# A change to a kernel

A Trainium2 kernel in raw Bass. Each change is traced through the code before it is run; then its result is given, and at the end why.

## The inputs

From the reference program:

~~~python
kernel_name = 'mk_conv_preact_d1_conv_nhwc768_9e1717'
_drawn_inputs = setup_inputs
def setup_inputs(seed: int = 0):
    np.random.seed(seed)
    _w = jnp.asarray
    def _rec_inputs():
        import jax
        import jax.numpy as jnp
        _gk = jax.random.key(seed)
        x = -0.0001538 + 1 * jax.random.normal(jax.random.fold_in(_gk, 1), (8, 32, 32, 768), jnp.float32)
        return x
    x = _rec_inputs()
    def _L0_conv_setup():
        import jax, jax.numpy as jnp
        import numpy as np
        B, Hs, Ws, DIM = (8, 32, 32, 768)
        NH, HD = (12, 64)
        def get_rel_pos(size, rel_pos):
            coords = jnp.arange(size)[:, None] - jnp.arange(size)[None, :] + (size - 1)
            return rel_pos[coords]
        key = jax.random.key(seed)
        ks = jax.random.split(key, 7)
        inv = 1.0 / np.sqrt(DIM)
        return {'x': jax.random.normal(ks[0], (B, Hs, Ws, DIM), jnp.float32), 'qkv_w': jax.random.normal(ks[1], (3 * DIM, DIM), jnp.float32) * inv, 'qkv_b': jax.random.normal(ks[2], (3 * DIM,), jnp.float32) * 0.02, 'proj_w': jax.random.normal(ks[3], (DIM, DIM), jnp.float32) * inv, 'proj_b': jax.random.normal(ks[4], (DIM,), jnp.float32) * 0.02, 'rel_pos_h': jax.random.normal(ks[5], (2 * Hs - 1, HD), jnp.float32) * 0.02, 'rel_pos_w': jax.random.normal(ks[6], (2 * Ws - 1, HD), jnp.float32) * 0.02}
    _L0_conv_all = _L0_conv_setup()
    _L0_conv_in = {k: v for k, v in _L0_conv_all.items() if k in ('qkv_w', 'qkv_b', 'proj_w', 'proj_b', 'rel_pos_h', 'rel_pos_w', )}
    del _L0_conv_all
    return {
        "x": x,
        "L0_conv_qkv_w": _L0_conv_in["qkv_w"],
        "L0_conv_qkv_b": _L0_conv_in["qkv_b"],
        "L0_conv_proj_w": _L0_conv_in["proj_w"],
        "L0_conv_proj_b": _L0_conv_in["proj_b"],
        "L0_conv_rel_pos_h": _L0_conv_in["rel_pos_h"],
        "L0_conv_rel_pos_w": _L0_conv_in["rel_pos_w"],
    }
def setup_inputs(seed=0):
    import zlib
    import numpy as np
    out = dict(_drawn_inputs(seed))
    spreads = {}
    factors = {'L0_conv_qkv_b': 2.739,
     'L0_conv_proj_b': 2.841,
     'L0_conv_rel_pos_h': 3.294,
     'L0_conv_rel_pos_w': 2.838}
    for name, (base, spread) in spreads.items():
        noise = np.random.default_rng([zlib.crc32(name.encode()), seed]).standard_normal(out[name].shape)
        drawn = base * np.exp(spread * noise) if base else spread * noise
        out[name] = jnp.asarray(drawn.astype(out[name].dtype))
    for name, factor in factors.items():
        out[name] = (out[name] * factor).astype(out[name].dtype)
    return out
~~~

## The kernel

This version passes the check below. Parts that the changes do not touch are left out, as marked.

~~~python
from contextlib import ExitStack
import numpy as np
import concourse.bass as bass
from concourse import mybir
F32 = mybir.dt.float32
F32R = mybir.dt.float32r
ACT = mybir.ActivationFunctionType
ALU = mybir.AluOpType
AX_X = mybir.AxisListType.X
P = 128
B, HS, WS, C = 8, 32, 32, 768
T = HS * WS
HALF = T // 2
QUAD = P // 4
NH, D = 12, 64
NPAIR = NH // 2
NIT = B * NPAIR
CB = C // P
KB = T // P
# ... lines 20 to 24 left out
def positive(value):
    return not isinstance(value, int) or value > 0
def words(ap):
    return ap.bitcast(F32)
def project_qkv(nc, x_t, w_t, bias_cols, group_mean, qk_hi, qk_lo, v_rows):
    QK = 2 * CB
    VN = C // 2
    VG = 2 * (HALF // P)
    NG = QK + VG
    BANKS, SLOTS = 5, 4
    with ExitStack() as ctx:
        sb = lambda name, shape, dt: ctx.enter_context(nc.sbuf_tensor(name, shape, dt))
        sem = lambda name: ctx.enter_context(nc.semaphore(name))
# ... lines 38 to 58 left out
        ps = ctx.enter_context(nc.psum_tensor("ps_qkv", [P, BANKS, HALF], F32))
# ... lines 60 to 63 left out
        w_hi_done = sem("w_hi_done")
# ... lines 65 to 84 left out
        def _(sp):
# ... lines 86 to 101 left out
            def image(i, last):
                for h in range(2):
# ... lines 104 to 117 left out
                    for g in range(VG):
                        sp.wait_ge(v_out, VG + n * VG + g + 1)
                        kb, c = h * (HALF // P) + g // 2, g % 2
                        dst = v_rows[i, c * (NPAIR // 2):(c + 1) * (NPAIR // 2), :, kb, :].rearrange("j p d -> p j d")
# ... lines 122 to 130 left out
        def _(act):
# ... lines 132 to 175 left out
        def _(pool):
# ... lines 177 to 180 left out
        def _(dve):
# ... lines 182 to 188 left out
            def statistics(i):
                base = 1 + i * STEPS
                first = isinstance(i, int) and i == 0
# ... lines 192 to 224 left out
            def image(i, last):
                normalise(2 * i + 1, 1, i)
                for h in range(2):
# ... lines 228 to 230 left out
                    for g in range(QK):
                        s = g % SLOTS
                        first = isinstance(n, int) and n == 0
# ... lines 234 to 256 left out
        def _(pe):
# ... lines 258 to 260 left out
            def image(i, last):
                for h in range(2):
                    n = 2 * i + h
                    pe.wait_ge(x_lo_done, n + 1)
                    for g in range(NG):
# ... lines 266 to 269 left out
                        else:
                            before = g - BANKS - QK if g >= BANKS else g - BANKS
                            pe.wait_ge(v_out, VG + n * VG + before + 1)
                        if g < QK:
                            out = ps[:, g % BANKS, :]
                            cols = slice(g * P, (g + 1) * P)
# ... lines 276 to 280 left out
                        else:
# ... lines 282 to 284 left out
                            cols = slice(2 * C + c * VN, 2 * C + (c + 1) * VN)
                            for k in range(CB):
                                a = [(x_hi, w_hi), (x_hi, w_lo), (x_lo, w_hi)]
                                for j, (x, w) in enumerate(a):
                                    last_mm = nc.tensor.matmul(out, x[:, h, k, toks], w[:, k, cols],
                                                               start=(k == 0 and j == 0), stop=(k == CB - 1 and j == 2))
                        last_mm.then_inc(group_done, 1)
                        first = isinstance(n, int) and n == 0
                        if h == 0 and not last and g == (QK + 5 if first else QK - 2):
                            group_average(gmean_ps, part_mean, moments[:, :], i + 1)
                        if h == 0 and not last and g == (QK + 7 if first else QK + 2):
# ... lines 296 to 298 left out
            group_average(gvar_ps, part_var, spread[:, 0:2], 0)
            pe.wait_ge(q_lo_done, 3)
            image(0, False)
# ... lines 302 to 315 stand in the diff
        sem = lambda name: ctx.enter_context(nc.semaphore(name))
        two = lambda name, shape, dt: [sb(f"{name}{i}", shape, dt) for i in range(2)]
        q_pair = [sb(f"q_pair{i}", [P, 2, T], F32R) for i in range(3)]
        k_crossed = two("k_crossed", [P, 2, T], F32R)
        q_biased = two("q_biased", [P, 2, T], F32R)
        k_biased = two("k_biased", [P, 2, T], F32R)
        q_max, k_max = ([shared[:, (2 * a + s) * 2 * T:(2 * a + s + 1) * 2 * T].rearrange("p (e t) -> p e t", e=2)
                         for s in range(2)] for a in range(2))
        q_local = two("q_local", [P, NVAR, HALF], F32R)
        k_local = sb("k_local", [P, 2 * P], F32R)
        v = two("v", [P, KB, P], F32)
        table_hi = sb("table_hi", [P, P], F32R)
# ... lines 328 to 333 stand in the diff
        den = sb("den", [P, HALF], F32)
        den_cols = sb("den_cols", [P, 2 * T // P], F32)
        rec_cols = sb("rec_cols", [P, 2 * T // P], F32)
        rec = sb("rec", [P, T], F32)
        o = sb("o", [P, T], F32)
        ones = sb("ones", [P, D], F32)
# ... lines 340 to 342 left out
        mx_t = sb("mx_t", [2 * KB, P], F32R)
        ps_s = pb("ps_s", [P, 2, T])
        ps_o = pb("ps_o", [P, T])
# ... lines 346 to 357 stand in the diff
        w_hi_done, w_lo_done = sem("w_hi_done2"), sem("w_lo_done")
        k_copied, q_copied = sem("k_copied"), sem("q_copied")
        tile_done, max_done, max_ready, max_t_ps, max_t_done = (
            sem(n) for n in ("tile_done", "max_done", "max_ready", "max_t_ps", "max_t_done"))
        wp_in = [sem(f"wp_in{i}") for i in range(4)]
        wp_hi_done, wp_lo_done = sem("wp_hi_done"), sem("wp_lo_done")
        s_done, exp_done, pv_done = sem("s_done"), sem("exp_done"), sem("pv_done")
        sums = [sem("sum0"), sem("sum1")]
        den_done, den_out, rec_small, raw_out, o_done = (
            sem(n) for n in ("den_done", "den_out", "rec_small", "raw_out", "o_done"))
        block = ctx.enter_context(nc.Block())
        SCORES = 2 * KB
# ... lines 370 to 390 stand in the diff
            for n in range(3):
                pair(n, n)
            with engine.Fori(0, NIT // 6 - 1) as j:
                for i in range(6):
                    pair(6 * j + 3 + i, (3 + i) % 6)
            for n in range(NIT - 3, NIT):
                pair(n, n % 6)
        def last_in_bank(bank, t):
            return max((i for i in range(t) if BANK[i] == bank), default=None)
        def offs_bank(n, c):
# ... lines 401 to 408 stand in the diff
        def _(sp):
            both = lambda src, n: src[n].rearrange("(e p) t -> p e t", e=2)
            def load_pair(n, u):
                sp.dma_start(words(q_pair[u][own[0], :, :]), both(q_hi_d, n)).then_inc(pair_in, 16)
                sp.dma_start(words(q_pair[u][own[1], :, :]), both(q_lo_d, n)).then_inc(pair_in, 16)
            def load_crossed(n, s):
                sp.dma_start(words(k_crossed[s][own[0], :, :]), both(k_lo_d, n)).then_inc(crossed_in, 16)
                sp.dma_start(words(k_crossed[s][own[1], :, :]), both(k_hi_d, n)).then_inc(crossed_in, 16)
            def load_w_high(n, s):
                sp.wait_ge(w_hi_done, 2 * (n + 1))
# ... lines 419 to 469 stand in the diff
            def load_wp(k):
                sp.dma_start(wp_slots[k % 4], proj_w_t[k * P:(k + 1) * P, :]).then_inc(wp_in[k % 4], 16)
            sp.wait_ge(memsets, 1)
            for a, table in enumerate(rel_tables):
                for e in range(2):
                    sp.dma_start(offs[own[e], 0, a * D:a * D + NREL], table).then_inc(tables_in, 16)
            load_pair(0, 0)
            load_max_operands(0, 0)
            sp.dma_start(raw[w_rows, :], one_hots[HS:]).then_inc(consts_in, 16)
            sp.dma_start(raw[top_rows, :], one_hots[0:HS]).then_inc(consts_in, 16)
            sp.dma_start(rec[w_rows, :], one_hots[HS:]).then_inc(consts_in, 16)
            sp.dma_start(rec[top_rows, :], one_hots[HS:]).then_inc(consts_in, 16)
            sp.dma_start(o[:, 0:2 * P], local_hots).then_inc(consts_in, 16)
            sp.dma_start(ident[:, :], identity).then_inc(consts_in, 16)
# ... lines 484 to 502 stand in the diff
                more = before(n, NIT - 2)
                if positive(SCORES * n):
                    sp.wait_ge(s_done, SCORES * n)
                if more:
                    load_pair(n + 2, (i + 2) % 3)
                if before(n, NIT - 1):
                    load_crossed(n + 1, 1 - s)
                    load_local(n + 1, 1 - s)
                    load_w_high(n + 1, 1 - s)
                    if positive(KB * n):
                        sp.wait_ge(pv_done, KB * n)
                    load_v(n + 1, 1 - s)
                if more:
                    sp.wait_ge(tile_done, TILES * (n + 1))
                    sp.wait_ge(k_copied, n + 1)
# ... lines 518 to 534 stand in the diff
                    for k in range(4, CB):
                        sp.wait_ge(wp_lo_done, k - 3)
                        load_wp(k)
                if before(n, NIT - 1):
                    load_max_rows(n + 1, 1 - s)
            pairs(sp, pair)
            store_o(NIT - 2)
            store_o(NIT - 1)
            sp.wait_ge(o_stored, 16 * NIT)
        @block.gpsimd
        def _(pool):
            nc.gpsimd.memset(offs[:, 0, 0:P], 0.0).then_inc(memsets, 1)
            nc.gpsimd.memset(ones[:, :], 1.0).then_inc(memsets, 1)
            nc.gpsimd.memset(mx[:, :], 0.0).then_inc(memsets, 1)
            def w_low(n, s, e):
# ... lines 550 to 556 stand in the diff
                w_low(0, 0, e)
                pool.wait_ge(w_lo_done, e + 1)
            def pair(n, i):
                if before(n, NIT - 1):
                    if positive(n):
                        for e in range(2):
                            pool.wait_ge(sums[e], (KB - 1) * n)
                    for e in range(2):
                        w_low(n + 1, 1 - i % 2, e)
                        pool.wait_ge(w_lo_done, 2 * (n + 1) + e + 1)
                for kb in range(1, KB):
                    for e in range(2):
                        pool.wait_ge(exp_done, SCORES * n + 2 * kb + e + 1)
                        if kb == 1:
                            if positive(n):
                                pool.wait_ge(den_done, n)
                            nc.gpsimd.tensor_tensor(prob_sum[:, e, :], prob[:, e, 0, :], prob[:, e, 1, :], ALU.add).then_inc(sums[e], 1)
                        else:
                            pool.wait_ge(sums[e], (KB - 1) * n + kb - 1)
                            nc.gpsimd.tensor_tensor(prob_sum[:, e, :], prob_sum[:, e, :], prob[:, e, kb % SLOTS, :],
# ... lines 577 to 579 left out
        def _(act):
            act.wait_ge(tables_in, 16 * 4)
            nc.scalar.activation(table_hi[:, :], offs[:, 0, 0:P], ACT.Identity).then_inc(table_hi_done, 1)
            act.wait_ge(tables_done, 1)
            def copy_offs(n, c):
# ... lines 585 to 594 stand in the diff
                if positive(n):
                    act.wait_ge(o_done, n)
                nc.scalar.activation(raw[:, :], ps_o[:, :], ACT.Identity).then_inc(raw_out, 1)
            def copy_k(n, s):
                act.wait_ge(max_in, MAX_IN * (n + 1))
                if positive(SCORES * (n - 1)):
                    act.wait_ge(s_done, SCORES * (n - 1))
                nc.scalar.activation(k_biased[s][own[0], :, :], words(k_max[s][own[0], :, :]), ACT.Identity).then_inc(k_copied, 1)
            def copy_q(n, s, u):
                act.wait_ge(pair_in, 32 * (n + 1))
                if positive(SCORES * (n - 1)):
# ... lines 606 to 621 stand in the diff
            for s in range(2):
                for e in range(2):
                    nc.scalar.activation(k_max[s][own[1], e, :], raw[own[1], :], ACT.Identity).then_inc(max_hots, 1)
# ... lines 625 to 627 left out
            for c in range(4):
                copy_offs(1, c)
            w_high(1, 1)
            def exp(n, kb, e):
                act.wait_ge(s_done, SCORES * n + 2 * kb + e + 1)
                if positive(KB * n + kb - SLOTS + 1):
# ... lines 634 to 636 left out
                nc.scalar.activation(prob[:, e, kb % SLOTS, :], ps_s[:, e, :], ACT.Exp).then_inc(exp_done, 1)
            def pair(n, i):
# ... lines 639 to 647 stand in the diff
                    if kb == 0 and positive(n):
# ... lines 649 to 656 stand in the diff
                        w_high(n + 2, s)
            pairs(act, pair)
            copy_output(NIT - 1)
        @block.vector
        def _(dve):
            dve.wait_ge(table_hi_done, 1)
            nc.vector.tensor_tensor(table_lo[:, :], offs[:, 0, 0:P], words(table_hi[:, :]), ALU.subtract).then_inc(tables_done, 1)
            def h_low(n, c):
                e, half, bank = c // 2, c % 2, offs_bank(n, c)
# ... lines 666 to 672 stand in the diff
                dve.wait_ge(tile_done, TILES * n + t + 1)
                if t == 0 and positive(n):
                    dve.wait_ge(max_ready, n)
                nc.vector.reduce_max(half_max[:, t:t + 1], aux[:, BANK[t] * HALF:(BANK[t] + 1) * HALF], AX_X).then_inc(max_done, 1)
            def negate_max(n):
                dve.wait_ge(max_done, TILES * (n + 1))
                if positive(n):
# ... lines 680 to 682 left out
                if positive(n):
                    dve.wait_ge(max_first_in, 16 * n)
                    dve.wait_ge(max_rest_in, 16 * (NVAR - 1) * n)
# ... lines 686 to 704 left out
            for c in range(4):
                h_low(1, c)
            for u in range(2 * KB):
                dve.wait_ge(tile_done, 2 * (u + 1))
                nc.vector.reduce_max(half_max[:, 2 * u:2 * u + 2], ps_s[:, u % 2, :].rearrange("p (h t) -> p h t", h=2),
                                     AX_X).then_inc(max_done, 2)
            dve.wait_ge(memsets, MEMSETS)
            negate_max(0)
            def pair(n, i):
                more = before(n, NIT - 2)
                last = isinstance(n, int) and n == NIT - 1
                def tiles(first, end):
                    if before(n, NIT - 1):
                        for t in range(first, end):
# ... lines 719 to 733 stand in the diff
                    negate_max(n + 1)
                if positive(n):
# ... lines 736 to 742 stand in the diff
                        dve.wait_ge(wp_hi_done, k + 1)
                        nc.vector.tensor_tensor(wp_lo[:, k, :], wp_slots[k % 4], words(wp_hi[:, k, :]),
                                                ALU.subtract).then_inc(wp_lo_done, 1)
            pairs(dve, pair)
            dve.wait_ge(den_done, NIT)
            nc.vector.reciprocal(rec[:, :], aux[:, :]).then_inc(last_rec, 1)
            dve.wait_ge(last_rec, 1)
            dve.wait_ge(raw_out, NIT)
            dve.wait_ge(o_stored, 16 * (NIT - 1))
            nc.vector.tensor_tensor(o[:, :], raw[:, :], rec[:, :], ALU.mult).then_inc(o_done, 1)
        @block.tensor
        def _(pe):
            def offsets(n, c, u):
                pe.wait_ge(pair_in, 32 * (n + 1))
                e, half, bank = c // 2, c % 2, offs_bank(n, c)
                cols, at = slice(half * HALF, (half + 1) * HALF), slice(bank * HALF, (bank + 1) * HALF)
                if isinstance(n, int) and n < 2:
                    if 4 * n + c >= 2:
# ... lines 761 to 768 stand in the diff
                e, qb, half = t // (2 * KB), t // 2 % KB, t % 2
                if t == 0:
                    pe.wait_ge(max_in, MAX_IN * (n + 1))
                    pe.wait_ge(w_hi_done, 2 * (n + 1))
                    pe.wait_ge(max_t_done, n)
# ... lines 774 to 785 stand in the diff
                mm.then_inc(tile_done, 1)
            def transpose_max(n):
                pe.wait_ge(max_ready, n + 1)
                nc.tensor.transpose(aux[:, 0:P], mx[:, :], ident[:, :]).then_inc(max_t_ps, 1)
            def local_scores(n, s, kb):
                if kb == 0:
                    pe.wait_ge(local_in, LOCAL_IN * (n + 1))
                    pe.wait_ge(max_first_in, 16 * (n + 1))
                if kb == 2:
                    pe.wait_ge(max_rest_in, 16 * (NVAR - 1) * (n + 1))
                if positive(SCORES * n + 2 * kb):
                    pe.wait_ge(exp_done, SCORES * n + 2 * kb)
                keys = slice(kb % 2 * P, (kb % 2 + 1) * P)
# ... lines 799 to 805 stand in the diff
                if kb == 0 and e == 0:
                    if j == 0:
                        pe.wait_ge(crossed_in, 32 * (n + 1))
# ... lines 809 to 815 stand in the diff
                    cols = slice(half * HALF, (half + 1) * HALF)
                    mm = nc.tensor.matmul(ps_s[:, e, cols], k[:, e, keys], q[:, e, cols], start=False, stop=(j == 1))
                if j == 1:
                    mm.then_inc(s_done, 1)
            def values(n, s, kb):
                pe.wait_ge(exp_done, SCORES * n + 2 * kb + 2)
                if kb == 0:
                    pe.wait_ge(v_in, 16 * (n + 1))
                    if positive(n):
                        pe.wait_ge(raw_out, n)
                for half in range(2):
                    for e in range(2):
                        cols = slice(half * HALF, (half + 1) * HALF)
                        mm = nc.tensor.matmul(ps_o[own[e], cols], v[s][:, kb, own[e]], prob[:, e, kb % SLOTS, cols],
# ... lines 830 to 840 stand in the diff
                    for half in range(2):
                        for e in range(2):
                            cols = slice(half * HALF, (half + 1) * HALF)
                            mm = nc.tensor.matmul(aux[own[e], cols], ones[:, :], prob_sum[:, e, cols], start=True, stop=True)
# ... lines 845 to 851 stand in the diff
            for n in range(2):
                for c in range(4):
                    offsets(n, c, n)
# ... lines 855 to 857 left out
            pe.wait_ge(max_in, MAX_IN)
            pe.wait_ge(w_hi_done, 2)
            for u in range(2 * KB):
                e, qb = u // KB, u % KB
                if u >= 2:
                    pe.wait_ge(max_done, 2 * (u - 1))
                for half in range(2):
                    cols = slice(half * HALF, (half + 1) * HALF)
                    mm = nc.tensor.matmul(ps_s[:, u % 2, cols], q_max[0][:, e, qb * P:(qb + 1) * P], k_max[0][:, e, cols],
                                          start=True, stop=True)
                mm.then_inc(tile_done, 2)
            pe.wait_ge(offs_out, 16)
            pe.wait_ge(h_lo_out, 8)
            transpose_max(0)
            pe.wait_ge(max_done, TILES)
            local_scores(0, 0, 0)
            def step(n, i, kb):
                s = i % 2
                t = FIRST_TILE[kb]
                more = before(n, NIT - 2)
                def fill(place):
                    nonlocal t
                    if before(n, NIT - 1):
                        for at, _ in TILE_AT[kb]:
# ... lines 882 to 889 stand in the diff
                scores(n, i, 0, kb, 0)
                fill(1)
# ... lines 892 to 899 left out
                elif positive(n):
                    values(n - 1, 1 - s, KB - 1)
                if kb == 1 and positive(n):
# ... lines 903 to 913 left out
def project_out(nc, x_t, o_pairs, w_hi, w_lo, v_bias_cols, bias_cols, out_t):
    with ExitStack() as ctx:
        sb = lambda name, shape, dt: ctx.enter_context(nc.sbuf_tensor(name, shape, dt))
        sem = lambda name: ctx.enter_context(nc.semaphore(name))
# ... lines 918 to 924 left out
        ps = ctx.enter_context(nc.psum_tensor("ps_y", [P, CB, HALF], F32))
# ... lines 926 to 933 left out
        def _(sp):
            def load_o(i, h):
                cols = slice(h * HALF, (h + 1) * HALF)
                sp.dma_start(o_raw[:, h], o_pairs[i].rearrange("j p t -> p j t")[:, :, cols]).then_inc(o_in[h], 16)
            def load_x(i, h):
                cols = slice(h * HALF, (h + 1) * HALF)
# ... lines 940 to 963 left out
        def _(act):
# ... lines 965 to 978 left out
        def _(dve):
# ... lines 980 to 1007 left out
        def _(pe):
            def image(i, first):
                for h in range(2):
                    n = 2 * i + h
                    pe.wait_ge(o_lo_done, n + 1)
                    for g in range(CB):
                        if not (first and h == 0):
                            pe.wait_ge(y_done, (n - 1) * CB + g + 1)
                        cols = slice(g * P, (g + 1) * P)
                        for k in range(CB):
                            for j, (w, o) in enumerate(((w_hi, o_hi), (w_hi, o_lo), (w_lo, o_hi))):
                                mm = nc.tensor.matmul(ps[:, g, :], w[:, k, cols], o[:, h, k, :],
                                                      start=(k == 0 and j == 0), stop=(k == CB - 1 and j == 2))
                        mm.then_inc(block_done, 1)
            image(0, True)
            with pe.Fori(1, B) as i:
                image(i, False)
def build(nc, io):
    scratch = lambda name, shape: nc.dram_tensor(name, shape, F32, kind="Internal").ap()
# ... lines 1027 to 1033 stand in the diff
    project_qkv(nc, io["x_t"], io["qkv_w_t"], io["qk_bias"], io["group_mean"],
                [by_image(a) for a in qk_hi], [by_image(a) for a in qk_lo],
                v_d.rearrange("(i j) p k d -> i j p k d", j=NPAIR))
    with ExitStack() as ctx:
# ... lines 1038 to 1044 stand in the diff
    q = np.arange(P) // PER_GROUP
# ... lines 1046 to 1055 stand in the diff
def kernel(x, L0_conv_qkv_w, L0_conv_qkv_b, L0_conv_proj_w, L0_conv_proj_b, L0_conv_rel_pos_h, L0_conv_rel_pos_w):
    import concourse.bacc as bacc
    from concourse.bass_utils import run_bass_kernel_spmd
    cols = lambda v: np.ascontiguousarray(np.asarray(v).reshape(-1, P).T)
    qkv_b = np.asarray(L0_conv_qkv_b)
    arrays = {
        "x_t": np.ascontiguousarray(np.asarray(x).reshape(B, T, C).transpose(0, 2, 1)),
        "qkv_w_t": np.ascontiguousarray(np.asarray(L0_conv_qkv_w).T),
        "proj_w_t": np.ascontiguousarray(np.asarray(L0_conv_proj_w).T),
# ... lines 1065 to 1071 stand in the diff
    nc = bacc.Bacc("TRN2", target_bir_lowering=False, num_devices=1)
    io = {n: nc.dram_tensor(n, a.shape, F32, kind="ExternalInput").ap() for n, a in arrays.items()}
    io["out_t"] = nc.dram_tensor("out_t", (B, C, T), F32, kind="ExternalOutput").ap()
    build(nc, io)
    result = run_bass_kernel_spmd(nc, [arrays], core_ids=[0])
    out = result.results[0]["out_t"]
    return np.ascontiguousarray(out.transpose(0, 2, 1)).reshape(B, HS, WS, C)
~~~

## The check

Each version is built for the chip and then run in the instruction-level simulator with its race detector on. The run must end, and the outputs must be finite and agree with the reference within bounds. A version can fail by a data race, a semaphore race, a deadlock, NaN or inf, wrong values, a read of memory that it has not written, or a refusal by the build. The simulator fills memory that was never written with NaN and refuses most reads of bytes that still belong to an earlier tile.

## Change 1, to the kernel above

~~~diff
--- before.py
+++ after.py
@@ -302,14 +302,13 @@
             with pe.Fori(1, B - 1) as i:
                 image(i, False)
             image(B - 1, True)
-def attend(nc, qk_hi, qk_lo, v_pairs, rel_tables, one_hots, local_hots, identity, h_scratch, w_scratch, den_scratch,
+def attend(nc, qk_hi, qk_lo, v_pairs, rel_tables, one_hots, local_hots, identity, h_scratch, h_shifted, w_scratch, den_scratch,
            rec_scratch, o_pairs, proj_w_t, shared):
     q_hi_d, k_hi_d = qk_hi
     q_lo_d, k_lo_d = qk_lo
     SLOTS = 4
     NVAR = HS // 8
     LOCAL = 17
-    HROWS = 2 * (D + HS - 1)
     with ExitStack() as ctx:
         sb = lambda name, shape, dt: ctx.enter_context(nc.sbuf_tensor(name, shape, dt))
         pb = lambda name, shape: ctx.enter_context(nc.psum_tensor(name, shape, F32))
@@ -328,6 +327,7 @@
         table_lo = sb("table_lo", [P, P], F32R)
         offs = sb("offs", [P, 2, T], F32)
         offs_low = sb("offs_low", [P, 2, T], F32)
+        by_column = lambda rows: rows.rearrange("p e t -> p (e t)").rearrange("p (w e h) -> p e h w", w=WS, e=2)
         prob = sb("prob", [P, 2, SLOTS, T], F32)
         prob_sum = sb("prob_sum", [P, 2, T], F32)
         raw = sb("raw", [P, T], F32)
@@ -346,12 +346,13 @@
         aux = pb("aux", [P, T])
         own = [slice(0, D), slice(D, P)]
         w_rows, top_rows = slice(D, D + WS), slice(D + WS, P)
-        w_raw = offs_low[w_rows, :, :]
+        offs_w, w_raw = by_column(offs[own[1], :, :]), by_column(offs_low[w_rows, :, :])
+        h_stored = [sem("h_stored0"), sem("h_stored1")]
         last_rec = sem("last_rec")
         tables_in, table_hi_done, tables_done = sem("tables_in"), sem("table_hi_done"), sem("tables_done")
         consts_in, max_hots, w_hots, memsets = sem("consts_in"), sem("max_hots"), sem("w_hots"), sem("memsets")
-        pair_in, crossed_in, local_in, max_in, w_in, offs_stored, max_first_in, max_rest_in, v_in, o_stored = (
-            sem(n) for n in ("pair_in", "crossed_in", "local_in", "max_in", "w_in", "offs_stored", "max_first_in",
+        pair_in, crossed_in, local_in, max_in, w_in, w_stored, h_shifted_done, max_first_in, max_rest_in, v_in, o_stored = (
+            sem(n) for n in ("pair_in", "crossed_in", "local_in", "max_in", "w_in", "w_stored", "h_shifted", "max_first_in",
                              "max_rest_in", "v_in", "o_stored"))
         den_stored, den_in, rec_stored, rec_in = (sem(n) for n in ("den_stored", "den_in", "rec_stored", "rec_in"))
         offs_done, offs_out, h_lo_out = sem("offs_done"), sem("offs_out"), sem("h_lo_out")
@@ -370,21 +371,20 @@
         TILES = 2 * 2 * KB
         TILE_AT = (((0, 0), (1, 1), (2, 0), (3, 1), (4, 0)),
                    ((0, 0), (1, 1), (3, 1)),
-                   ((0, 1), (1, 0), (2, 1), (4, 1)),
-                   ((0, 1), (1, 0), (2, 1), (4, 1)),
-                   ((0, 1), (1, 0), (2, 1), (4, 1)),
+                   ((1, 1), (3, 1)),
+                   ((0, 1), (2, 1), (4, 1)),
                    ((0, 1), (1, 0), (2, 1), (3, 0), (4, 1), (4, 0)),
-                   ((0, 0), (0, 1), (1, 0), (2, 1), (3, 0), (4, 1)),
+                   ((0, 1), (0, 0), (1, 1), (2, 0), (3, 1), (4, 0)),
+                   ((0, 1), (0, 0), (1, 1), (2, 0), (3, 1), (4, 0), (4, 1)),
                    ())
-        OFFS_STEP = (1, 2, 3, 4)
-        OFFS_PLACE = (2, 4, 4, 4)
+        OFFS_AT = ((1, 2), (2, 0), (2, 4), (3, 3))
         PER_STEP = [len(at) for at in TILE_AT]
         FIRST_TILE = [sum(PER_STEP[:kb]) for kb in range(KB + 1)]
         BANK = [bank for at in TILE_AT for _, bank in at]
         MEMSETS = 3
         LOCAL_IN = 16 * 4
         MAX_IN = 16 * 3
-        OFFS_STORED = 16 * 6
+        H_SHIFTED = 16 * 4
         wp_slots = [offs[:, 0, 0:C], offs[:, 1, 0:C], offs_low[:, 0, 0:C], offs_low[:, 1, 0:C]]
         wp_hi, wp_lo = (shared[:, i * CB * C:(i + 1) * CB * C].rearrange("p (k n) -> p k n", k=CB) for i in range(2))
         def pairs(engine, pair):
@@ -401,8 +401,6 @@
             return c % 2 if isinstance(n, int) and n < 2 else 0
         def before(n, end):
             return not isinstance(n, int) or n < end
-        def by_column(ap):
-            return ap.rearrange("p (w h) -> p h w", h=HS)
         def by_row(ap):
             return ap.rearrange("p (h w) -> p h w", w=WS)
         @block.sync
@@ -419,51 +417,43 @@
                 sp.dma_start(words(q_biased[s][top_rows, :, :]), words(q_max[s][w_rows, :, :])).then_inc(w_in, 16)
             def load_v(n, s):
                 sp.dma_start(v[s][:, :, :], v_pairs[n]).then_inc(v_in, 16)
-            def store_offs(n, s, e):
+            def store_h(n, s, e):
                 sp.wait_ge(offs_out, 8 * n + 4 * (e + 1))
-                sp.dma_start(w_scratch[s, e], offs[own[1], e, :]).then_inc(offs_stored, 16)
+                sp.dma_start(h_scratch[s, e, 0], offs[own[0], e, :]).then_inc(h_stored[e], 16)
                 sp.wait_ge(h_lo_out, 4 * n + 2 * (e + 1))
-                for low, src in enumerate((offs, offs_low)):
-                    dst = bass.AP(h_scratch.tensor, ((2 * s + e) * HROWS + low) * T, [[2 * T, D], [2 * T + WS, HS], [1, WS]])
-                    sp.dma_start(dst, by_row(src[own[0], e, :])).then_inc(offs_stored, 16)
+                sp.dma_start(h_scratch[s, e, 1], offs_low[own[0], e, :]).then_inc(h_stored[e], 16)
+            def store_w(n, s):
+                sp.dma_start(w_scratch[s], offs[own[1], :, :].rearrange("p e t -> p (e t)")).then_inc(w_stored, 16)
+            def shift_h(n, s, e):
+                sp.wait_ge(h_stored[e], 32 * (n + 1))
+                for low in range(2):
+                    src = bass.AP(h_scratch.tensor, ((2 * s + e) * 2 + low) * D * T, [[T, HS], [T + WS, HS], [1, WS]])
+                    dst = h_shifted[s, e].rearrange("(j low) t -> low j t", low=2)[low]
+                    sp.dma_start(dst.rearrange("j (a b) -> j a b", b=WS), src).then_inc(h_shifted_done, 16)
             def load_max_operands(n, s):
                 sp.dma_start(words(q_max[s][own[0], :, :]), both(q_hi_d, n)).then_inc(max_in, 16)
                 sp.dma_start(words(k_max[s][own[0], :, :]), both(k_hi_d, n)).then_inc(max_in, 16)
             def load_h_high(n, s):
-                sp.wait_ge(offs_stored, OFFS_STORED * (n + 1))
-                src = bass.AP(h_scratch.tensor, (2 * s * HROWS + 2 * (HS - 1)) * T, [[2 * T, HS], [HROWS * T, 2], [1, T]])
+                sp.wait_ge(h_shifted_done, H_SHIFTED * (n + 1))
+                src = h_shifted[s].rearrange("e (j low) t -> low j e t", low=2)[0]
                 sp.dma_start(words(q_max[s][top_rows, :, :]), src).then_inc(max_in, 16)
             def load_w(n, s):
-                for e in range(2):
-                    src = bass.AP(w_scratch.tensor, (2 * s + e) * D * T, [[T, WS], [T + HS, WS], [1, HS]])
-                    sp.dma_start(w_raw[:, e, :].rearrange("p (a b) -> p a b", b=HS), src).then_inc(w_in, 16)
+                sp.wait_ge(w_stored, 16 * (n + 1))
+                src = bass.AP(w_scratch.tensor, s * D * 2 * T, [[2 * T, WS], [2 * T + 2 * HS, WS], [1, 2 * HS]])
+                dst = offs_low[w_rows, :, :].rearrange("p e t -> p (e t)").rearrange("p (w b) -> p w b", b=2 * HS)
+                sp.dma_start(dst, src).then_inc(w_in, 16)
             def load_local(n, s):
                 for g in range(4):
                     e, half = g // 2, g % 2
                     rows = slice(32 * g, 32 * g + LOCAL - 1)
-                    src = bass.AP(h_scratch.tensor, ((2 * s + e) * HROWS + 2 * (HS - 1)) * T + half * HALF,
-                                  [[T, LOCAL - 1], [(LOCAL - 1) * T, NVAR], [1, HALF]])
+                    src = h_shifted[s, e].rearrange("(v r) t -> r v t", v=NVAR)[:, :, half * HALF:(half + 1) * HALF]
                     sp.dma_start(words(q_local[s][rows, :, :]), src).then_inc(local_in, 16)
             def load_max_rows(n, s):
                 sp.wait_ge(max_t_done, n + 1)
                 src = words(mx_t[:, :])
-                for var in range(NVAR):
+                for var in reversed(range(NVAR)):
                     dst = words(q_local[s][LOCAL - 1:P:32, var, :]).rearrange("p (a b) -> p a b", b=P)
-                    sp.dma_start(dst, src).then_inc(max_rest_in if var else max_first_in, 16)
-            def reshape_denominators(n):
-                sp.wait_ge(den_out, n + 1)
-                sp.dma_start(den_scratch.rearrange("e (h t) -> (e h) t", h=2), den[0:P:QUAD, :]).then_inc(den_stored, 16)
-                sp.wait_ge(den_stored, 16 * (n + 1))
-                sp.dma_start(den_cols[:, :], den_scratch.rearrange("e (p j) -> (e p) j", j=2 * T // P)).then_inc(den_in, 16)
-            def spread_reciprocals(n):
-                sp.wait_ge(rec_small, n + 1)
-                sp.dma_start(rec_scratch.rearrange("e (p j) -> (e p) j", j=2 * T // P), rec_cols[:, :]).then_inc(rec_stored, 16)
-                if positive(n):
-                    sp.wait_ge(o_done, n)
-                sp.wait_ge(rec_stored, 16 * (n + 1))
-                for e in range(2):
-                    src = bass.AP(rec_scratch.tensor, e * T, [[0, D], [1, T]])
-                    sp.dma_start(rec[own[e], :], src).then_inc(rec_in, 16)
+                    sp.dma_start(dst, src).then_inc(max_first_in if var == NVAR - 1 else max_rest_in, 16)
             def store_o(n):
                 sp.wait_ge(o_done, n + 1)
                 sp.dma_start(o_pairs[n], o[:, :]).then_inc(o_stored, 16)
@@ -484,19 +474,27 @@
             sp.wait_ge(pair_in, 32)
             load_pair(1, 1)
             for e in range(2):
-                store_offs(0, 0, e)
+                store_h(0, 0, e)
+            store_w(0, 0)
+            for e in range(2):
+                shift_h(0, 0, e)
+            load_w(0, 0)
             load_h_high(0, 0)
-            load_w(0, 0)
             load_local(0, 0)
             load_crossed(0, 0)
             load_w_high(0, 0)
             load_v(0, 0)
-            load_max_operands(1, 1)
             for e in range(2):
-                store_offs(1, 1, e)
-            load_h_high(1, 1)
+                store_h(1, 1, e)
+            store_w(1, 1)
+            for e in range(2):
+                shift_h(1, 1, e)
             sp.wait_ge(w_lo_done, 2)
             load_w(1, 1)
+            sp.wait_ge(tile_done, 2)
+            sp.wait_ge(k_copied, 1)
+            load_max_operands(1, 1)
+            load_h_high(1, 1)
             load_max_rows(0, 0)
             def pair(n, i):
                 s = i % 2
@@ -518,17 +516,15 @@
                     load_max_operands(n + 2, s)
                 if positive(n - 1):
                     store_o(n - 2)
-                if positive(n):
-                    reshape_denominators(n - 1)
                 if more:
-                    store_offs(n + 2, s, 0)
-                if positive(n):
-                    spread_reciprocals(n - 1)
-                if more:
-                    store_offs(n + 2, s, 1)
+                    store_h(n + 2, s, 0)
+                    shift_h(n + 2, s, 0)
+                    store_h(n + 2, s, 1)
+                    sp.wait_ge(w_lo_done, 2 * (n + 2))
+                    store_w(n + 2, s)
+                    load_w(n + 2, s)
+                    shift_h(n + 2, s, 1)
                     load_h_high(n + 2, s)
-                    sp.wait_ge(w_lo_done, 2 * (n + 2))
-                    load_w(n + 2, s)
                 if isinstance(n, int) and n == NIT - 1:
                     for k in range(4):
                         load_wp(k)
@@ -550,7 +546,7 @@
                 pool.wait_ge(w_hi_done, 2 * n + e + 1)
                 if positive(SCORES * (n - 1)):
                     pool.wait_ge(s_done, SCORES * (n - 1))
-                nc.gpsimd.tensor_tensor(by_row(q_biased[s][w_rows, e, :]), by_column(w_raw[:, e, :]),
+                nc.gpsimd.tensor_tensor(by_row(q_biased[s][w_rows, e, :]), w_raw[:, e],
                                         words(by_row(q_max[s][w_rows, e, :])), ALU.subtract).then_inc(w_lo_done, 1)
             pool.wait_ge(memsets, MEMSETS)
             for e in range(2):
@@ -585,10 +581,11 @@
                 e, half, bank = c // 2, c % 2, offs_bank(n, c)
                 act.wait_ge(offs_done, 4 * n + c + 1)
                 if half == 0 and positive(n):
-                    act.wait_ge(offs_stored, OFFS_STORED * n)
+                    act.wait_ge(h_stored[e], 32 * n)
+                    act.wait_ge(w_stored, 16 * n)
                 cols, at = slice(half * HALF, (half + 1) * HALF), slice(bank * HALF, (bank + 1) * HALF)
                 nc.scalar.activation(offs[own[0], e, cols].bitcast(F32R), aux[own[0], at], ACT.Identity).then_inc(offs_out, 1)
-                nc.scalar.activation(by_column(offs[own[1], e, :])[:, half * HS // 2:(half + 1) * HS // 2, :],
+                nc.scalar.activation(offs_w[:, e, half * HS // 2:(half + 1) * HS // 2, :],
                                      by_row(aux[own[1], at]), ACT.Identity).then_inc(offs_out, 1)
             def copy_output(n):
                 act.wait_ge(pv_done, KB * (n + 1))
@@ -606,16 +603,32 @@
                     act.wait_ge(s_done, SCORES * (n - 1))
                 nc.scalar.activation(q_biased[s][own[0], :, :], words(q_pair[u][own[0], :, :]), ACT.Identity).then_inc(q_copied, 1)
             def w_high(n, s):
-                act.wait_ge(w_in, 16 * (3 * n + 2))
+                act.wait_ge(w_in, 32 * n + 16)
                 if positive(n - 1):
                     act.wait_ge(tile_done, TILES * (n - 1))
                 for e in range(2):
-                    nc.scalar.activation(by_row(q_max[s][w_rows, e, :]), by_column(w_raw[:, e, :]), ACT.Identity).then_inc(w_hi_done, 1)
+                    nc.scalar.activation(by_row(q_max[s][w_rows, e, :]), w_raw[:, e], ACT.Identity).then_inc(w_hi_done, 1)
             def copy_denominators(n):
                 act.wait_ge(den_done, n + 1)
                 if positive(n):
                     act.wait_ge(den_stored, 16 * n)
-                nc.scalar.activation(den[:, :], aux[:, 0:HALF], ACT.Identity).then_inc(den_out, 1)
+                nc.scalar.activation(den[:, :], aux[:, HALF:T], ACT.Identity).then_inc(den_out, 1)
+            def store_denominators(n):
+                act.wait_ge(den_out, n + 1)
+                act.dma_start(den_scratch.rearrange("e (h t) -> (e h) t", h=2), den[0:P:QUAD, :]).then_inc(den_stored, 16)
+            def load_denominators(n):
+                act.wait_ge(den_stored, 16 * (n + 1))
+                act.dma_start(den_cols[:, :], den_scratch.rearrange("e (p j) -> (e p) j", j=2 * T // P)).then_inc(den_in, 16)
+            def store_reciprocals(n):
+                act.wait_ge(rec_small, n + 1)
+                act.dma_start(rec_scratch.rearrange("e (p j) -> (e p) j", j=2 * T // P), rec_cols[:, :]).then_inc(rec_stored, 16)
+            def spread_reciprocals(n):
+                if positive(n):
+                    act.wait_ge(o_done, n)
+                act.wait_ge(rec_stored, 16 * (n + 1))
+                for e in range(2):
+                    src = bass.AP(rec_scratch.tensor, e * T, [[0, D], [1, T]])
+                    act.dma_start(rec[own[e], :], src).then_inc(rec_in, 16)
             for c in range(4):
                 copy_offs(0, c)
             act.wait_ge(consts_in, 16 * 6)
@@ -639,9 +652,13 @@
                 s = i % 2
                 more = before(n, NIT - 2)
                 for kb in range(KB):
+                    if kb == 2 and more:
+                        copy_offs(n + 2, 1)
                     exp(n, kb, 0)
                     if kb == 1 and more:
                         copy_offs(n + 2, 0)
+                    if kb == 3 and positive(n):
+                        load_denominators(n - 1)
                     exp(n, kb, 1)
                     if kb == 0 and before(n, NIT - 1):
                         copy_k(n + 1, 1 - s)
@@ -649,8 +666,13 @@
                         copy_output(n - 1)
                     if kb == 1 and positive(n):
                         copy_denominators(n - 1)
-                    if kb in OFFS_STEP[1:] and more:
-                        copy_offs(n + 2, OFFS_STEP.index(kb))
+                        store_denominators(n - 1)
+                    if kb in (2, 3) and more:
+                        copy_offs(n + 2, kb)
+                    if kb == 4 and positive(n):
+                        store_reciprocals(n - 1)
+                    if kb == 5 and positive(n):
+                        spread_reciprocals(n - 1)
                     if kb == 5 and before(n, NIT - 1):
                         copy_q(n + 1, 1 - s, (i + 1) % 3)
                     if kb == 6 and more:
@@ -666,7 +688,7 @@
                 cols, at = slice(half * HALF, (half + 1) * HALF), slice(bank * HALF, (bank + 1) * HALF)
                 dve.wait_ge(offs_out, 8 * n + 2 * c + 1)
                 if half == 0 and positive(n):
-                    dve.wait_ge(offs_stored, OFFS_STORED * n)
+                    dve.wait_ge(h_stored[e], 32 * n)
                 nc.vector.tensor_tensor(offs_low[own[0], e, cols].bitcast(F32R), aux[own[0], at], offs[own[0], e, cols],
                                         ALU.subtract).then_inc(h_lo_out, 1)
             def row_max(n, t):
@@ -719,15 +741,22 @@
                             row_max(n + 1, t)
                 for kb in range(KB):
                     first, end = FIRST_TILE[kb], FIRST_TILE[kb + 1]
-                    if kb == OFFS_STEP[0]:
+                    if kb == 1:
                         tiles(first, first + 2)
                         if more:
                             h_low(n + 2, 0)
                         tiles(first + 2, end)
+                    elif kb == 2:
+                        tiles(first, first + 1)
+                        if more:
+                            h_low(n + 2, 1)
+                        tiles(first + 1, end)
+                        if more:
+                            h_low(n + 2, 2)
                     else:
                         tiles(first, end)
-                        if kb in OFFS_STEP and more:
-                            h_low(n + 2, OFFS_STEP.index(kb))
+                        if kb == 3 and more:
+                            h_low(n + 2, 3)
                     if kb == 3 and positive(n):
                         invert_denominators(n - 1)
                 if before(n, NIT - 1):
@@ -736,7 +765,7 @@
                     normalise(n - 1)
                 if last:
                     dve.wait_ge(k_copied, NIT)
-                    dve.wait_ge(w_in, 48 * NIT)
+                    dve.wait_ge(w_in, 32 * NIT)
                     for k in range(CB):
                         dve.wait_ge(wp_in[k % 4], 16 * (k // 4 + 1))
                         nc.vector.tensor_copy(wp_hi[:, k, :], wp_slots[k % 4]).then_inc(wp_hi_done, 1)
@@ -761,8 +790,12 @@
                         pe.wait_ge(offs_out, 8 * n + 2 * (c - 1))
                         pe.wait_ge(h_lo_out, 4 * n + c - 1)
                 else:
-                    behind = last_in_bank(0, FIRST_TILE[OFFS_STEP[c]] + sum(at[0] <= OFFS_PLACE[c] for at in TILE_AT[OFFS_STEP[c]]))
+                    step, place = OFFS_AT[c]
+                    behind = last_in_bank(0, FIRST_TILE[step] + sum(at < place for at, _ in TILE_AT[step]))
                     pe.wait_ge(max_done, TILES * (n - 1) + behind + 1)
+                    if c > 0:
+                        pe.wait_ge(offs_out, 8 * n + 2 * c)
+                        pe.wait_ge(h_lo_out, 4 * n + c)
                 nc.tensor.matmul(aux[:, at], table_hi[:, :], q_pair[u][:, e, cols], start=True, stop=False)
                 nc.tensor.matmul(aux[:, at], table_lo[:, :], q_pair[u][:, e, cols], start=False, stop=True).then_inc(offs_done, 1)
             def max_tile(n, s, t, place, kb):
@@ -774,12 +807,11 @@
                 behind = last_in_bank(BANK[t], t)
                 if behind is not None:
                     pe.wait_ge(max_done, TILES * n + behind + 1)
-                if kb == 2 and BANK[t] == 0 and positive(n - 1):
+                if t == FIRST_TILE[2] and positive(n - 1):
                     pe.wait_ge(den_out, n - 1)
-                if kb - 1 in OFFS_STEP[1:] and BANK[t] == 0 and before(n, NIT - 1):
-                    c = OFFS_STEP.index(kb - 1)
-                    pe.wait_ge(offs_out, 8 * (n + 1) + 2 * (c + 1))
-                    pe.wait_ge(h_lo_out, 4 * (n + 1) + c + 1)
+                if t == FIRST_TILE[4] + 1 and before(n, NIT - 1):
+                    pe.wait_ge(offs_out, 8 * (n + 2))
+                    pe.wait_ge(h_lo_out, 4 * (n + 2))
                 bank = slice(BANK[t] * HALF, (BANK[t] + 1) * HALF)
                 mm = nc.tensor.matmul(aux[:, bank], q_max[s][:, e, qb * P:(qb + 1) * P],
                                       k_max[s][:, e, half * HALF:(half + 1) * HALF], start=True, stop=True)
@@ -799,7 +831,7 @@
                 for g in range(4):
                     rows = slice(32 * g, 32 * g + LOCAL)
                     nc.tensor.matmul(ps_s[:, g // 2, g % 2 * HALF:(g % 2 + 1) * HALF], k_local[rows, keys],
-                                     q_local[s][rows, kb // 2, :], start=True, stop=False)
+                                     q_local[s][rows, NVAR - 1 - kb // 2, :], start=True, stop=False)
             def scores(n, i, e, kb, j):
                 s = i % 2
                 keys = slice(kb * P, (kb + 1) * P)
@@ -809,7 +841,7 @@
                     else:
                         pe.wait_ge(k_copied, n + 1)
                         pe.wait_ge(q_copied, n + 1)
-                        pe.wait_ge(w_in, 16 * 3 * (n + 1))
+                        pe.wait_ge(w_in, 32 * (n + 1))
                         pe.wait_ge(w_lo_done, 2 * (n + 1))
                 k, q = ((k_crossed[s], q_pair[i % 3]), (k_biased[s], q_biased[s]))[j]
                 for half in range(2):
@@ -830,11 +862,8 @@
                                               start=(kb == 0), stop=(kb == KB - 1))
                 mm.then_inc(pv_done, 1)
             def denominators(n):
-                if before(n, NIT - 3):
-                    pe.wait_ge(offs_out, 8 * (n + 3) + 2)
-                    pe.wait_ge(h_lo_out, 4 * (n + 3) + 1)
-                elif n == NIT - 3:
-                    pe.wait_ge(max_done, TILES * (n + 2) + last_in_bank(0, FIRST_TILE[2]) + 1)
+                if before(n, NIT - 2):
+                    pe.wait_ge(max_done, TILES * (n + 2) + FIRST_TILE[2])
                 for e in range(2):
                     pe.wait_ge(sums[e], (KB - 1) * (n + 1))
                 if isinstance(n, int) and n == NIT - 1:
@@ -845,7 +874,7 @@
                 else:
                     for g in range(4):
                         cols = slice(g % 2 * HALF, (g % 2 + 1) * HALF)
-                        mm = nc.tensor.matmul(aux[g * QUAD:(g + 1) * QUAD, 0:HALF], ones[:, 0:QUAD], prob_sum[:, g // 2, cols],
+                        mm = nc.tensor.matmul(aux[g * QUAD:(g + 1) * QUAD, HALF:T], ones[:, 0:QUAD], prob_sum[:, g // 2, cols],
                                               start=True, stop=True)
                 mm.then_inc(den_done, 1)
             pe.wait_ge(tables_done, 1)
@@ -882,8 +911,9 @@
                             if at == place:
                                 max_tile(n + 1, 1 - s, t, place, kb)
                                 t += 1
-                    if more and kb in OFFS_STEP and OFFS_PLACE[OFFS_STEP.index(kb)] == place:
-                        offsets(n + 2, OFFS_STEP.index(kb), (i + 2) % 3)
+                    for c in range(4):
+                        if more and OFFS_AT[c] == (kb, place):
+                            offsets(n + 2, c, (i + 2) % 3)
                 if kb == KB - 1 and before(n, NIT - 1):
                     transpose_max(n + 1)
                 fill(0)
@@ -1027,7 +1057,8 @@
     qk_hi = [scratch(f"{n}_hi_d", (NIT, P, T)) for n in "qk"]
     qk_lo = [scratch(f"{n}_lo_d", (NIT, P, T)) for n in "qk"]
     v_d = scratch("v_d", (NIT, P, KB, P))
-    h_scratch, w_scratch = scratch("h_d", (2, 2, 2 * (D + HS - 1), T)), scratch("w_d", (2, 2, D, T))
+    h_scratch, h_shifted = scratch("h_d", (2, 2, 2, D, T)), scratch("h_shifted_d", (2, 2, 2 * HS, T))
+    w_scratch = scratch("w_d", (2, D, 2 * T))
     den_scratch, rec_scratch = scratch("den_d", (2, T)), scratch("rec_d", (2, T))
     o_d = scratch("o_d", (NIT, P, T))
     by_image = lambda ap: ap.rearrange("(i j) p t -> i (j p) t", j=NPAIR)
@@ -1038,7 +1069,7 @@
         shared = ctx.enter_context(nc.sbuf_tensor("shared", [P, 2 * CB * C], F32R))
         wp_hi, wp_lo = (shared[:, i * CB * C:(i + 1) * CB * C].rearrange("p (k n) -> p k n", k=CB) for i in range(2))
         attend(nc, qk_hi, qk_lo, v_d, (io["rel_h_t"], io["rel_w_t"]), io["one_hots"], io["local_hots"], io["identity"],
-               h_scratch, w_scratch, den_scratch, rec_scratch, o_d, io["proj_w_t"], shared)
+               h_scratch, h_shifted, w_scratch, den_scratch, rec_scratch, o_d, io["proj_w_t"], shared)
         project_out(nc, io["x_t"], o_d.rearrange("(i j) p t -> i j p t", j=NPAIR), wp_hi, wp_lo, io["v_bias"],
                     io["proj_bias"], io["out_t"])
 def shape_constants():
@@ -1046,10 +1077,10 @@
     token = np.arange(T)
     j = np.arange(HS)[:, None]
     row, key = np.arange(P)[:, None] % 32, np.arange(2 * P)[None, :]
-    near = row // 2 == key // WS
+    near = row // 2 == 7 - key // WS
     return {
         "group_mean": (q[:, None] == q[None, :]).astype(np.float32) / PER_GROUP,
-        "one_hots": np.concatenate([j == token // WS, WS - 1 - j == token % WS]).astype(np.float32),
+        "one_hots": np.concatenate([HS - 1 - j == token // WS, WS - 1 - j == token % WS]).astype(np.float32),
         "local_hots": np.where(row < 16, near, row == 16).astype(np.float32),
         "identity": np.eye(P, dtype=np.float32),
     }
@@ -1065,7 +1096,7 @@
         "qk_bias": cols(qkv_b[:2 * C]),
         "v_bias": cols(qkv_b[2 * C:]),
         "proj_bias": cols(L0_conv_proj_b),
-        "rel_h_t": np.ascontiguousarray(np.asarray(L0_conv_rel_pos_h).T[:, ::-1]),
+        "rel_h_t": np.ascontiguousarray(np.asarray(L0_conv_rel_pos_h).T),
         "rel_w_t": np.ascontiguousarray(np.asarray(L0_conv_rel_pos_w).T),
         **shape_constants(),
     }
~~~

### Trace

1. Hunks in order.
 - Signature gains `h_shifted`; HROWS is dropped.
 - `by_column` becomes a view of `[P,2,T]` rows as (w e h); `offs_w` and `w_raw` use it.
 - Semaphores `h_stored[0..1]`, `w_stored`, `h_shifted_done` replace `offs_stored`.
 - TILE_AT is re-dealt; OFFS_AT replaces OFFS_STEP/OFFS_PLACE.
 - SP: `store_h`, `store_w`, `shift_h`, `load_h_high`, `load_w` (one DMA), `load_local`, `load_max_rows` reversed; denominator DMAs leave SP.
 - Prologue: `load_max_operands(1, 1)` moves later.
 - Pool and ACT operands use the new views; ACT gains four denominator DMA helpers; the den bank moves from 0 to 1.
 - DVE: `h_low` order. PE: `offsets`, `max_tile` and `denominators` waits; `q_local` variant reversed.
 - DRAM shapes, one_hots, near, and rel_h_t not reversed.

2. Tile count. PER_STEP = 5,3,2,3,6,6,7,0, which sums to 32 = TILES (2*2*8). FIRST_TILE = 0,5,8,10,13,19,25,32,32. The banks are: step 0: 0,1,0,1,0; step 1: 0,1,1; step 2: 1,1; step 3: 1,1,1; step 4: 1,0,1,0,1,0; step 5: 1,0,1,0,1,0; step 6: 1,0,1,0,1,0,1. Places within each step ascend: 0,0,1,2,3,4,4 for step 6. `fill` takes tiles in sequence, so places match banks.

3. Height values. Table column r; row r of offs is q·rel_h[r]. The need is rel_h[qh - kh + 31]. `shift_h`: src offset, j stride T, then a stride T+WS: element (j,a,b) reads row j+a at token a*WS+b. So j = 31-kh; one_hots `HS-1-j == token//WS` agrees. Rows reach 31+31=62, and NREL is 63 at most; D=64 rows exist. The top rows carry one_hots[0:HS] (k side) and h_high for j. Old source: row HS-1+j-a of the reversed table equals rel[62-(31+j-a)] = rel[31-j+a], j=kh. The new form is consistent.

4. Local rows. `h_shifted[s,e]` has 2*HS=64 rows, (j low), viewed as "(v r)" with v=4, r=16: v covers j=8v..8v+7, so kh = 31-j lies in 24-8v..31-8v. `kb` holds keys 128kb, kh 4kb..4kb+3; variant v = 3-kb//2 covers kh 8(kb//2)..8(kb//2)+7. Keys slice kb%2 selects key//WS 0..7; row//2 = 7-key//WS: j=8v+7-(kh%8) = 31-kh when v = 3-kb//2. This holds. First use is v=3, and `load_max_rows` sends var 3 to `max_first_in`; the rest is used at kb=2. Row 16 is filled in every variant. `local_hots` shape is unchanged.

5. Width. w_scratch[s] is (D, 2T) written as `offs[own[1]]` flattened: row r, columns w*64+e*32+h. `load_w` has steps [2T, 32],[2T+64, 32],[1,64]: row j+w, column w*64+b. Destination `(w b)` b=64 gives (w e h), which is `w_raw`. Row 62 at most, in range. The one-hot 31-j for w is unchanged. ACT writes `offs_w[:, e, half*16:(half+1)*16, :]`, indexed [p,e,h,w], with input `by_row(aux)` of (16,32); shapes agree. Partition starts are 64 throughout. The rearrange "p (e t)" with e and t merged is contiguous.

6. Does interleaving e in `offs_w` break storage order? `store_w` sits after both `store_h`, whose last wait on offs_out is 8n+8. In the pair it is after store_h(n+2,s,1). On ACT, `copy_offs` for c=0 waits `h_stored[0] >= 32n` and `w_stored >= 16n`, with n the new index: all n earlier stores are done. For c=2 it waits h_stored[1]. The h_stored waits need no other DMA outstanding: stores of n+1 are issued only after offs_out of n+1. But low store: `offs_low[own[0]]` written by h_low after the h_stored wait. Good. ACT offs_low writes are none.

7. `w_raw` overwrite: `load_w(n+2)` overwrites `offs_low[64:96]` read by w_high(n+1) and w_low(n+1). SP waits w_lo_done 2(n+2), covering Pool for n+1. ACT's w_high(n+1) is waited on by Pool's w_hi_done wait. This closes. In the prologue, load_w(1,1) follows w_lo_done>=2.

8. w_in counts: per n, load_w 16 and load_w_high 16. Order in prologue: load_w(0), load_w_high(0), load_w(1): 16, 32, 48. w_high(n) waits 32n+16: n=1 gives 48; load_w_high(0) is needed before it. In pair n: load_w_high(n+1), then load_w(n+2). w_high(n+2) waits 32(n+2)+16 =, for n=0, 80: load_w_high(1)=64, load_w(2)=80. Full totals only, so safe. load_w_high(n+1) also precedes load_w(n+2) without wait, but the waits are on totals. The final 32*NIT agrees.

9. max_in: load_max_operands twice plus load_h_high = 48. copy_k(n) waits the total. Prologue for 1 now waits tile_done>=2 and k_copied>=1. Does the SP wait block a needed DMA? tile_done at u=0 needs max_in 48 and w_hi_done 2, both from DMAs already issued. k_copied 1 is in left-out prologue code on ACT or pair(0) `copy_k(n+1)`; the visible prologue lines 625-627 are hidden. The pair's own form waits `k_copied >= n+1`. `max_hots` k_max writes precede copies on ACT. q_max[1], k_max[1] rows are distinct buffers, so the wait only delays. ACT's copy_offs(1,*) needs offs_done, then w_high(1) waits w_in 48, which SP issues before the k_copied wait, after w_lo_done 2. Pool w_low(0) needs w_hi_done from w_high(0). No cycle seen.

10. h_shifted_done per n: 2e*2 low=4 DMAs=64; `H_SHIFTED = 16*4`=64. shift_h rewrites h_shifted[s] for n+2 while load_local(n) and load_h_high(n) read it. load_h_high(n): max_in was awaited by tiles, then SP's tile_done wait. load_local(n) is confirmed through local_in in local_scores(n), followed by s_done; SP waits s_done SCORES*n, which for pair n covers only n-1's scores. tile_done TILES*(n+1), tiles of n+1 in pair n at step 6, comes after local_scores(n,...,0) on PE. That carries local_in LOCAL_IN*(n+1). Closed; at n=0, TILES*1 is prologue tiles, yet offs_out 8*3-4 in store_h(2) needs PE offsets in step 1 of pair 0, after local_scores(0). Closed. h_scratch[s] rewritten by store_h(n+2) after shift_h(n): max_in includes load_h_high, which waited h_shifted_done. Closed; w_scratch likewise through w_in.

11. PE aux bank 0: offsets c at (1,2),(2,0),(2,4),(3,3). c=0: at<2 in step 1 gives tiles 0..6; last bank 0 is t=5. max_done base TILES*(n-1) with n as n+2 is TILES*(n+1), right. c=1..3 wait offs_out 8n+2c and h_lo_out 4n+c, the previous chunk. Next bank 0 tile is t=14 = FIRST_TILE[4]+1: waits offs_out 8(n+2) with n the tile index, i.e. chunk n+1's four copies. Right.

12. DVE order. Step 1: tiles 5,6, h_low 0, tile 7. Tile 7 is bank 1 place 3, offsets c=0 at place 2: no block. Step 2: tile 8, h_low 1, tile 9, h_low 2: PE tile 9 (place 3) needs tile 8's max; offsets 2 at place 4. Step 3: tiles, h_low 3. ACT: copy_offs 1 before exp(kb 2,e 0). Offsets 1 at (2,0) needs h_lo of 0 and offs_out of 0. PE scores of step 2 follow, so no cycle.

13. Denominators use bank 1, in step kb=1 for n-1 on PE. The wait is `max_done >= TILES*(n+2)+FIRST_TILE[2]` with argument n-1: TILES*(n+1)+8, all eight tiles including bank 1's t=7. The place is hidden but in kb==1, after values; if before tile 7 is issued it would deadlock. Tile 7 is at place 3, and "if kb == 1" follows the elif after fill(1) and hidden lines. `before(n, NIT-3)` in the old code required offs_out for chunk 0 at place 2, so the call sat after place 2; the old NIT-3 branch waited on t at most FIRST_TILE[2]-1 in bank 0. Whether it stands after fill(3) is among hidden lines 892 to 899; the comparable old offsets wait puts it near the end of the step. The last pair has no tiles: argument NIT-2 skips the wait. Right.

14. Bank 1 afterwards: t==8 waits den_out >= n-1 when positive(n-1), with n tile index = pair+1: den_out >= pair, i.e. copy_denominators(pair-1). Right. ACT's copy_denominators comes after exp(n,1,1); PE waits at tile 8 (place 1 of step 2), after the scores of step 1. Before that, ACT runs exp(1,0) and copy_offs(n+2,0), both fed. DVE at tile 8 waits alike; h_low 1 sits after tile 8, while offsets 1 precedes on PE. Closed.

15. ACT DMAs. store_denominators waits den_out on its own engine. load waits den_stored 16n; rec chain: invert on DVE at kb 3 waits den_in, hidden, from load at kb 3. store_reciprocals at kb 4 waits rec_small from DVE after step 3 tiles and h_low 3, which needs copy_offs 3 on ACT at kb 3, earlier. spread at kb 5 waits o_done >= n-1, from the preceding pair's normalise, at its end. `rec` is also overwritten only after that. den_cols reuse: invert(n-1) precedes by rec_small. rec_scratch rewritten after rec_in was consumed by normalise, not itself awaited at the store, yet ACT waited o_done(n-1) in copy_output (o_done >= n), covering the earlier spread. Final pair: the reciprocals of NIT-2 still run; NIT-1 uses the direct path on aux.

16. Startup NaN: rec top rows and one_hots: rec top is one_hots[HS:], unchanged. table column 63 is memset, row 63 unused. w_scratch and h_scratch are fully written before reads. ACT is a legal HWDGE issuer; the Trainium skill's DMA page names SP and ACT as such.

17. Forecast. No race or cycle was found. The riskiest new access is the denominators' write into bank 1, closed by the FIRST_TILE[2] max_done wait and the den_out wait at tile 8; the hidden call place leaves a small hang risk. The shifted-height indices agree end to end, so a pass is expected.

Verdict before the run: it passes the check (chance of passing: 79 in 100).

### Result

The version failed with a semaphore race.

~~~text
SemaphoreRace: SP (I-4053) increments semaphore 147:max_in from 96 to 112 and is not ordered after PE (I-9093)'s wait for it >= 96, which can be met by SP (I-4031) (incremented it to 64), SP (I-4032) (incremented it to 80), SP (I-4034) (incremented it to 96) and also by SP (I-4032) (incremented it to 80), SP (I-4034) (incremented it to 96) and this update: on hardware the wait may pass after either.
~~~

## Trying a fix

PE waits for `max_in` >= 96, that is `MAX_IN * (n + 1)` for tile set 1. I-4031 and I-4032 fit the two DMAs of `load_max_operands(1, 1)` and I-4034 `load_h_high(1, 1)`. I-4053, from 96 to 112, fits the first DMA of `load_max_operands(2, 0)`. In `pair(0)` SP waits only for prologue tiles, `k_copied` 1 and `w_hi_done` 4. Before the change `load_w(1, 1)` stood behind `load_h_high(1, 1)`, so that last wait likely covered these loads through `w_in`; the change moved them behind `load_w(1, 1)`. SP must know that all 96 have landed, or be ordered after the waits for 96. Later pairs wait for `pv_done` `KB * n`, which PE raises after its wait on `max_in`; `positive(KB * n)` skips that at n = 0. One prologue wait on `max_in` therefore suffices and keeps the new order.

~~~diff
--- before.py
+++ after.py
@@ -496,4 +496,5 @@
             load_max_operands(1, 1)
             load_h_high(1, 1)
+            sp.wait_ge(max_in, 2 * MAX_IN)
             load_max_rows(0, 0)
             def pair(n, i):
~~~

Six DMAs of 16 make 96, all issued before the new wait, so it cannot hang on its own. `load_max_operands(2, 0)` then follows every increment that PE's wait counts, and the same holds for ACT's `copy_k(1, ...)`. No other count moves. `h_stored`, `w_stored` and `h_shifted_done` are awaited by SP before their next increments. What remains is a later fault that this one hid, such as the left-out place of `denominators`. Chance of passing: 80 in 100.

The patched version passed the check.

The patched version passed the check; it was not run on a chip. It cures the fault: `load_max_operands(2, 0)` is issued only after all 96 of `max_in` have landed, and the moved loads stay where the change put them. It gives up one prologue overlap, since `load_max_rows(0, 0)` is now issued only after `load_h_high(1, 1)` has landed. The place of `denominators` rests on left-out lines. What `w_in` ordered earlier can be read from the printed ones: `load_w_high(1, 1)` waits for `w_hi_done` 4, which ACT raises after its wait for `w_in`, and before the change that wait counted both DMAs of `load_w(1, 1)`.

## Why change 1 failed

For a wait for at least a count, an increment outside that count is safe when it is ordered after the wait, or after the increments that the wait counted. In pair 0 the failing version had neither.

What protected these lines before the change was that wait on another semaphore, `w_in` >= 80 in `w_high(1, 1)`: the DMA page of the Trainium skill says that a semaphore's strongly ordered write lands after that SDMA engine's earlier writes, so a later DMA's completion, here on the same queue and on all 16 engines, covered the loads issued before it.

A chip could be harmed. The same page says that DMAs in flight sharing a semaphore can satisfy a wait early, here through engines running ahead, so tiles could read operands that have not landed.

The trace in hindsight. Step 9 is where it went wrong. It checked `max_in` as a total of 48, looked for a cycle, and said "distinct buffers, so the wait only delays". It never asked whether the next increment could arrive before the waits for 96 had passed, nor what the old place before `load_w(1, 1)` had ordered.

Step 10 misread the guard: "tile_done TILES*(n+1), tiles of n+1 in pair n at step 6". With 32 tiles a pair, that value counts tiles of pairs 0 to n. The step noticed "prologue tiles" at n=0 but treated that as an exception.

Step 8's "Full totals only, so safe" is false as a rule, because a later DMA's increments can make up a total.

Writing 48, 96 and 112 beside `sp.wait_ge(tile_done, TILES * (n + 1))` and `sp.wait_ge(k_copied, n + 1)` would have shown that both guards prove only the tiles and the copy of pair n. From pair 1 on, `sp.wait_ge(pv_done, KB * n)` supplies the missing order; pair 0 skips it, and the patched version fills that gap in the prologue.

To carry over. When a change reorders DMAs that share a counting semaphore, check that the first increment of the next round is ordered after every wait of the last round, or after completion of all its DMAs; recount which round each guarding wait proves, and check the first round by itself where a guard is skipped.
